# A change to a kernel

A Trainium2 kernel in raw Bass. Each change is traced through the code before it is run; then its result is given, and at the end why.

## The inputs

From the reference program:

~~~python
kernel_name = 'mk_seq_postln_d1_jaxref_r4_309a5f'
~~~

The reference program's inputs, by name, type and shape:

~~~text
L0_attn_x: float32 [8, 512, 256]
L0_attn_in_proj_w: float32 [512, 256]
L0_attn_in_proj_b: float32 [512]
L0_attn_conv_w: float32 [256, 1, 4]
L0_attn_conv_b: float32 [256]
L0_attn_bc_w: float32 [32, 256]
L0_attn_bc_b: float32 [32]
L0_attn_dt_w: float32 [256, 256]
L0_attn_dt_b: float32 [256]
L0_attn_A_log: float32 [256, 16]
L0_attn_D: float32 [256]
L0_attn_out_w: float32 [256, 256]
L0_attn_out_b: float32 [256]
L0_attn_ln_g: float32 [256]
L0_attn_ln_b: float32 [256]
L0_ffn_router_weight: float32 [8, 256]
L0_ffn_router_bias: float32 [8]
L0_ffn_gate_up_proj: float32 [8, 1024, 256]
L0_ffn_gate_up_proj_bias: float32 [8, 1024]
L0_ffn_down_proj: float32 [8, 256, 512]
L0_ffn_down_proj_bias: float32 [8, 256]
~~~

## The kernel

This version passes the check below. Parts that the changes do not touch are left out, as marked.

~~~python
from contextlib import ExitStack
import numpy as np
import concourse.bass as bass
from concourse import mybir
F32 = mybir.dt.float32
F32R = mybir.dt.float32r
BF16 = mybir.dt.bfloat16
U32 = mybir.dt.uint32
I32 = mybir.dt.int32
ALU = mybir.AluOpType
ACT = mybir.ActivationFunctionType
AX = mybir.AxisListType
P = 128
SEQS, LEN, D = 8, 512, 256
TOKENS = SEQS * LEN
STATE, TAPS = 16, 4
HALVES = D // P
CHPG = P // STATE
GROUPS = D // CHPG
QUADS = GROUPS // 4
SLOTS = GROUPS // 2
TT = LEN // P
EPS = 1e-5
E, TOPK, INNER = 8, 4, 512
# ... lines 25 to 30 left out
CH = INNER // P
KD = D // P
W_GU, W_D, W_B = KD * 2 * INNER, CH * D, 2 * CH + D
W_ALL = W_GU + W_D + W_B
class Seq:
    def __init__(self, half, off):
        self.off, self.half = off, half
        self.n = 2 * half + off
        self.p = off % 2
        self.use = half + off // 2
    def at(self, d):
        return Seq(self.half, self.off + d)
class Round:
    FIRST, LAST = -1, SEQS + 1
    LOOP = range(3, SEQS - 1)
    def __init__(self, seq, like):
        self.s, self.like = seq, like
        self.a = like + 1 < SEQS
# ... lines 49 to 58 stand in the diff
        per = len(self.blocks()) // 2
        return k % 2, k // 2 + 1 + (0 if isinstance(self.s.half, int) else per * (self.s.n - self.like))
def rounds(eng):
    lo, hi = Round.LOOP.start, Round.LOOP.stop
    for i in range(Round.FIRST, lo):
# ... lines 64 to 88 left out
PLANNED = TILES + 2
CONSTANTS = constants()
class Steps:
    def __init__(self, eng, sem, use, per):
        self.eng, self.sem, self.base, self.per, self.k = eng, sem, use * per, per, 0
    def then(self, ins):
        self.k += 1
        ins.then_inc(self.sem, 1)
        self.eng.wait_ge(self.sem, self.base + self.k)
    def last(self, ins):
        self.k += 1
        ins.then_inc(self.sem, 1)
# ... lines 101 to 104 left out
def build(nc, ctx, ins, out):
    def sem(name):
        return ctx.enter_context(nc.semaphore(name))
    def sb(name, *shape, dt=F32, at=ctx):
        return at.enter_context(nc.sbuf_tensor(name, [P, *shape], dt))
    def ps(name, cols, at=ctx):
        return at.enter_context(nc.psum_tensor(name, [P, cols], F32))
    queues = nc.dram_tensor("queues", [E * QUEUE + TILE, ROW], F32).ap()
    total = nc.dram_tensor("total", [TOKENS + TILE, D], F32).ap()
    total_rows = total[0:TOKENS, :].rearrange("(s t p) d -> s p t d", t=TT, p=P)
    out_rows = out.rearrange("s (t p) d -> s p t d", p=P)
    ident = sb("ident", P)
    base = sb("base", E)
    c_queue = sb("c_queue", E)
    c_spill = sb("c_spill", SUBS)
    scrap = sb("scrap", 2)
    neg_half = sb("neg_half", TT)
    one = ctx.enter_context(ExitStack())
    NW = 2 * D + D + D + 2 * STATE
    IN, DT_, OUT, BC = 0, 2 * D, 3 * D, 4 * D
    w_hi = sb("w_hi", KD, NW, dt=F32R, at=one)
    w_lo = sb("w_lo", KD, NW, dt=F32R, at=one)
    bc_hi = sb("bc_hi", KD, 2, P, dt=F32R, at=one)
    bc_lo = sb("bc_lo", KD, 2, P, dt=F32R, at=one)
    pick = sb("pick", 8, P, dt=F32R, at=one)
    gather = sb("gather", 4, 32, at=one)
# ... lines 131 to 133 left out
    rate = sb("rate", GROUPS, at=one)
# ... lines 135 to 137 left out
    skip = sb("skip", HALVES, at=one)
# ... lines 139 to 143 left out
    ln_b = sb("ln_b", D, at=one)
    b_router = sb("b_router", E, at=one)
    before = sb("before", P, dt=BF16, at=one)
# ... lines 147 to 156 left out
    xc = [sb(f"xc{i}", HALVES, LEN, at=one) for i in range(2)]
# ... lines 158 to 160 left out
    relu = sb("relu", HALVES, LEN, at=one)
    expo = sb("expo", HALVES, LEN, at=one)
    rest = sb("rest", HALVES, LEN, at=one)
    dt_st = [sb(f"dt_st{i}", 2 * HALVES, LEN, dt=F32R, at=one) for i in range(2)]
# ... lines 165 to 172 stand in the diff
    y_lo = sb("y_lo", HALVES, LEN, dt=F32R, at=one)
# ... lines 174 to 179 stand in the diff
    logp = x1t
    lg = sb("lg", TT, E, at=one)
    cmp = sb("cmp", 2, TT, E, E, at=one)
    rank = sb("rank", TT, E, at=one)
# ... lines 184 to 186 left out
    den = sb("den", 2, TT, at=one)
    place = sb("place", TT, E, at=one)
    spot = sb("spot", TT, TOPK, E, at=one)
    spot_sum = sb("spot_sum", TT, TOPK, at=one)
# ... lines 191 to 199 stand in the diff
    bank_full = [sem(f"bank_full{i}") for i in range(2)]
    bank_read = [sem(f"bank_read{i}") for i in range(2)]
    s_xt_hi, s_xt_lo, s_silu, s_xc_hi, s_xc_lo = (sem(n) for n in ("s_xt_hi", "s_xt_lo", "s_silu", "s_xc_hi", "s_xc_lo"))
    s_exp, s_log, s_rest0, s_rest, s_sum, s_dt, s_u = (sem(n) for n in ("s_exp", "s_log", "s_rest0", "s_rest", "s_sum", "s_dt", "s_u"))
# ... lines 204 to 218 stand in the diff
        loads.append((to, src))
    for k, to in enumerate((raw_w0, raw_w1)):
        for name, at, n in (("w_in_t", IN, 2 * D), ("w_dt_t", DT_, D), ("w_out_t", OUT, D), ("w_bc_t", BC, 2 * STATE)):
            load(to[:, at:at + n], ins[name][k * P:(k + 1) * P, :])
# ... lines 223 to 247 left out
    def after(eng, s, n):
        if not isinstance(n, int) or n > 0:
            eng.wait_ge(s, n)
    def pair_of(t):
        quad = t // 2
        return quad, quad // 4, quad % 4, (2 * (t % 2), 2 * (t % 2) + 1)
    def flat(ap):
        return ap.rearrange("p a b -> p (a b)")
# ... lines 256 to 259 left out
    def pe_stage1(pe):
# ... lines 261 to 266 left out
        def product(out, hi, lo, rhs_hi, rhs_lo, stop=True):
            for k in range(KD):
                for n, (a, b) in enumerate(((hi, rhs_hi), (hi, rhs_lo), (lo, rhs_hi))):
                    mm = pe.matmul(out, a(k), b(k), start=(k == 0 and n == 0),
                                   stop=(k == KD - 1 and n == 2 and stop))
            return mm
        def weight(at, n, part):
            return lambda k: part[:, k, at:at + n]
        def project(r, m):
            bank, done = block(r, f"in{m}")
            if m == 0:
                pe.wait_ge(s_xt_hi, r.s.at(1).n + 1)
                pe.wait_ge(s_xt_lo, r.s.at(1).n + 1)
            at = IN + m * P
            product(bank[:, :], weight(at, P, w_hi), weight(at, P, w_lo),
                    lambda k: xt_hi[:, k, :], lambda k: xt_lo[:, k, :]).then_inc(done, 1)
        def convolve(r, h):
            bank, done = block(r, f"cv{h}")
            src, n = r.block(f"in{h}")
            pe.wait_ge(bank_read[src], n)
            for j in range(TAPS):
                mm = pe.matmul(bank[:, :], taps[:, TAPS * h + j, :], xpad[:, h, j:j + LEN],
                               start=(j == 0), stop=(j == TAPS - 1))
            mm.then_inc(done, 1)
        def from_xc(r, name, hi, lo):
            bank, done = block(r, name)
            if name == "dt0":
# ... lines 294 to 301 stand in the diff
                pe.wait_ge(s_lo, s.n + 1)
# ... lines 303 to 322 stand in the diff
            bank, done = block(r, f"o{b}")
            s = r.s.at(-1)
            if b == 0:
                pe.wait_ge(s_y_hi, s.n + 1)
                pe.wait_ge(s_y_lo, s.n + 1)
            for i in range(2):
                to = bank[:, i * D:(i + 1) * D]
# ... lines 330 to 333 left out
                mm = pe.matmul(to, ones_r[0:1, :], bo_lo[0:1, :], start=False, stop=True)
            mm.then_inc(done, 1)
        def transpose_rows(r, k):
            bank, done = block(r, f"tr{k}")
            s = r.s.at(-2)
            pe.wait_ge(s_x1, s.n + 1)
            for t in range(TT):
                mm = pe.transpose(bank[:, t * P:(t + 1) * P], rows[s.p][:, t, k * P:(k + 1) * P], ident[:, :])
            mm.then_inc(done, 1)
        def route(r):
            bank, done = block(r, "rt")
# ... lines 345 to 347 left out
            for t in range(TT):
                for k in range(KD):
                    mm = pe.matmul(bank[:, t * E:(t + 1) * E], x1t[:, k, t * P:(t + 1) * P], wr[:, k, :],
                                   start=(k == 0), stop=(k == KD - 1))
            mm.then_inc(done, 1)
        def count(r):
            bank, done = block(r, "cnt")
# ... lines 355 to 357 left out
            for t in range(TT):
                n = TT - t
                mm = pe.matmul(bank[:, (t + 1) * E:(TT + 1) * E], ones[:, :],
                               chosen[:, t:t + 1, :].broadcast_to([P, n, E]), start=False, stop=(t == TT - 1),
                               skip_group_check=True)
# ... lines 363 to 396 stand in the diff
            s = r.s.at(1)
            bank, done = full(act, r, f"in{m}")
            if m == 2:
                after(act, s_y, s.n - 1)
            to = xpad[:, m, TAPS - 1:TAPS - 1 + LEN] if m < 2 else sg[s.p][:, m - 2, :]
            act.activation(to, bank[:, :], ACT.Identity, bias=b_in[:, m:m + 1]).then_inc(done, 1)
        def store_conv(r, h):
            s = r.s.at(1)
            bank, done = full(act, r, f"cv{h}")
            after(act, s_skip, 2 * (s.n - 1))
# ... lines 407 to 413 stand in the diff
            act.activation(flat(sg[s.p][:, :, :]), flat(sg[s.p][:, :, :]), ACT.Silu).then_inc(s_silu, 1)
        def split_xc(r):
            s = r.s.at(1)
            act.wait_ge(s_silu, 2 * s.n + 1)
            act.activation(flat(xc_hi[:, :, :]), flat(xc[s.p][:, :, :]), ACT.Copy).then_inc(s_xc_hi, 1)
        def store_dt(r, h):
            bank, done = full(act, r, f"dt{h}")
            if h == 0:
                after(act, s_lo, r.s.at(1).n)
            act.activation(relu[:, h, :], bank[:, :], ACT.Relu, bias=b_dt[:, h:h + 1])
            act.activation(expo[:, h, :], bank[:, :], ACT.Abs, bias=b_dt[:, h:h + 1]).then_inc(done, 1)
        def softplus(r):
# ... lines 426 to 428 left out
            act.activation(flat(expo[:, :, :]), flat(expo[:, :, :]), ACT.Exp, scale=-1.0).then_inc(s_exp, 1)
# ... lines 430 to 432 left out
            act.activation(flat(logp[:, :, :]), flat(expo[:, :, :]), ACT.Ln, bias=1.0).then_inc(s_log, 1)
        def store_bc(r, i):
            s = r.s.at(1)
            bank, done = full(act, r, ("bb", "cc")[i])
            after(act, s_read, SLOTS * (s.n - 1))
            to = (b_rep, c_rep)[i][s.p]
            act.activation(to[:, :], bank[:, :], ACT.Identity, bias=b_bc[:, i:i + 1]).then_inc(done, 1)
        def split_scan_inputs(r):
            s = r.s.at(1)
            act.wait_ge(s_dt, s.n + 1)
            act.wait_ge(s_u, s.n + 1)
            after(act, s_pu, SLOTS * (s.n - 1))
            for st, src in ((dt_st, expo), (u_st, relu)):
# ... lines 446 to 459 stand in the diff
            act.wait_ge(s_y, s.n + 1)
            after(act, s_x1, s.n)
# ... lines 462 to 468 stand in the diff
            s = r.s.at(-1)
# ... lines 470 to 475 stand in the diff
            act.activation(x1t[:, k, :], bank[:, :], ACT.Copy).then_inc(done, 1)
        def router_exp(r):
# ... lines 478 to 512 stand in the diff
    def dve_setup(dve):
        dve.wait_ge(s_const, SETUP)
        dve.memset(neg_half[:, :], -0.5)
        dve.tensor_copy(w_hi[:, 0, :], raw_w0)
# ... lines 517 to 519 left out
        dve.tensor_copy(flat(pick[:, :, :]), raw_pick).then_inc(s_set_dve, 1)
# ... lines 521 to 523 left out
        dve.tensor_tensor(bo_lo[0:1, :], b_out, bo_hi[0:1, :].bitcast(F32), ALU.subtract)
        for i in range(HALVES * TAPS):
            dve.tensor_scalar(taps[:, i, :], ident[:, :], tap[:, i:i + 1], None, ALU.mult)
        for h in range(2):
            dve.memset(xpad[:, h, 0:TAPS - 1], 0.0)
            dve.memset(decay[h][:, :, 0:1], 0.0)
            dve.memset(rows[h][:, :, :], 0.0)
        dve.memset(chosen[:, :, :], 0.0)
        dve.tensor_copy(before[:, :], c_before)
        dve.tensor_copy(ones[:, :], c_ones).then_inc(s_set_dve, 1)
        dve.wait_ge(s_set_dve, 2)
        for k in range(KD):
            for part, to in ((w_hi, bc_hi), (w_lo, bc_lo)):
                for i in range(2):
                    src = part[:, k, BC + STATE * i:BC + STATE * (i + 1)].bitcast(F32)
                    dve.tensor_copy(to[:, k, i, :].rearrange("p (r n) -> p r n", n=STATE),
                                    src.unsqueeze(1).broadcast_to([P, CHPG, STATE]))
        dve.wait_ge(s_set_act, 1)
        dve.tensor_scalar(rate[:, :], rate[:, :], -1.0, None, ALU.mult).then_inc(s_set_dve, 1)
    def dve_stage1(dve):
# ... lines 544 to 551 stand in the diff
               .then_inc(s_xt_lo, 1)
        def split_xc(r):
            s = r.s.at(1)
            dve.wait_ge(s_xc_hi, s.n + 1)
            dve.tensor_tensor(flat(xc_lo[:, :, :]), flat(xc[s.p][:, :, :]), f32(flat(xc_hi[:, :, :])), ALU.subtract)\
               .then_inc(s_xc_lo, 1)
        def softplus_rest(r):
            s = r.s.at(1)
            dve.wait_ge(s_exp, s.n + 1)
            dve.tensor_scalar(flat(rest[:, :, :]), flat(expo[:, :, :]), 1.0, -1.0, ALU.add, ALU.add).then_inc(s_rest0, 1)
            dve.wait_ge(s_log, s.n + 1)
            dve.tensor_tensor(flat(relu[:, :, :]), flat(relu[:, :, :]), flat(logp[:, :, :]), ALU.add).then_inc(s_sum, 1)
        def scan_inputs(r):
# ... lines 565 to 567 left out
            dve.tensor_tensor(flat(expo[:, :, :]), flat(relu[:, :, :]), flat(rest[:, :, :]), ALU.add).then_inc(s_dt, 1)
            dve.wait_ge(s_dt, s.n + 1)
            dve.tensor_tensor(flat(relu[:, :, :]), flat(expo[:, :, :]), flat(xc[s.p][:, :, :]), ALU.mult).then_inc(s_u, 1)
        def split_scan_inputs(r):
            s = r.s.at(1)
            dve.wait_ge(s_hi, s.n + 1)
            for st, src in ((dt_st, expo), (u_st, relu)):
                dve.tensor_tensor(st[s.p][64:128, 0::2, :], src[0:64, :, :], f32(st[s.p][0:64, 0::2, :]), ALU.subtract)
                last = dve.tensor_tensor(st[s.p][0:64, 1::2, :], src[64:128, :, :], f32(st[s.p][64:128, 1::2, :]),
                                         ALU.subtract)
            last.then_inc(s_lo, 1)
        def weigh_inputs(r, t):
            s = r.s
# ... lines 581 to 599 stand in the diff
            dve.wait_ge(s_skip, 2 * s.n + 2)
            dve.tensor_tensor(flat(y[:, :, :]), flat(y[:, :, :]), flat(sg[s.p][:, :, :]), ALU.mult).then_inc(s_y, 1)
        def split_y(r):
            s = r.s.at(-1)
# ... lines 604 to 606 left out
        def add_input(r, b):
            s = r.s.at(-1)
            bank, done = full(dve, r, f"o{b}")
            if b == 0:
                dve.wait_ge(s_x, 16 * (s.n + 1))
            dve.tensor_tensor(flat(z[:, 2 * b:2 * b + 2, :]), bank[:, :], flat(x[:, 2 * b:2 * b + 2, :]), ALU.add)\
               .then_inc(done, 1)
        def statistics(steps, which):
            for t in range(TT):
                last = dve.bn_stats(stats[:, which, t, :], z[:, t, :])
            steps.then(last)
            dve.memset(scrap[:, 0:1], 0.0)
# ... lines 619 to 625 stand in the diff
            dve.wait_ge(bank_read[bank], n)
            bank, n = r.block("o0")
            dve.wait_ge(bank_read[bank], n)
# ... lines 629 to 655 stand in the diff
            bank, done = full(dve, r, "rt")
            steps = Steps(dve, s_route, s.n, ROUTE_STEPS)
            dve.tensor_tensor(lg[:, :, :], bank[:, 0:TT * E].rearrange("p (t e) -> p t e", e=E),
                              b_router[:, :].unsqueeze(1).broadcast_to([P, TT, E]), ALU.add).then_inc(done, 1)
# ... lines 660 to 670 left out
            dve.tensor_scalar(chosen[:, 0:TT, :], rank[:, :, :], float(TOPK), None, ALU.is_lt).then_inc(s_chosen, 1)
# ... lines 672 to 674 left out
        def weigh_experts(r, steps):
            s = r.s.at(-2)
            dve.wait_ge(s_rexp, 2 * s.n + 2)
            dve.wait_ge(s_chosen, s.n + 1)
            steps.then(dve.tensor_tensor(ex[:, :, :], ex[:, :, :], chosen[:, 0:TT, :], ALU.mult))
            steps.then(dve.tensor_reduce(den[:, 0, :], ex[:, :, :], AX.X, ALU.add))
            steps.then(dve.reciprocal(den[:, 1, :], den[:, 0, :]))
            dve.tensor_tensor(rows[s.p][:, :, COL_WEIGHT:COL_WEIGHT + E], ex[:, :, :],
                              den[:, 1, :].unsqueeze(2).broadcast_to([P, TT, E]), ALU.mult)
            steps.then(dve.tensor_copy(rows[s.p][:, :, COL_TOKEN].bitcast(I32), token[:, :]))
            steps.then(dve.tensor_scalar(token[:, :], token[:, :], float(LEN), None, ALU.add))
        def places(r, steps):
            s = r.s.at(-2)
            bank, done = full(dve, r, "cnt")
            steps.then(dve.tensor_tensor(place[:, :, :], bank[:, 0:TT * E].rearrange("p (t e) -> p t e", e=E),
                                         base[:, :].unsqueeze(1).broadcast_to([P, TT, E]), ALU.add))
            dve.tensor_tensor(base[:, :], base[:, :], bank[:, TT * E:(TT + 1) * E], ALU.add).then_inc(done, 1)
            steps.then(dve.tensor_tensor(spot[:, :, :, :], rank[:, :, :].unsqueeze(2).broadcast_to([P, TT, TOPK, E]),
                                         slot[:, :, :].unsqueeze(1).broadcast_to([P, TT, TOPK, E]), ALU.is_equal))
            steps.then(dve.tensor_tensor(spot[:, :, :, :], spot[:, :, :, :],
                                         place[:, :, :].unsqueeze(2).broadcast_to([P, TT, TOPK, E]), ALU.mult))
# ... lines 696 to 701 stand in the diff
                    weigh_inputs(r, t)
                if t == 0 and r.c:
# ... lines 704 to 743 stand in the diff
            quad, _, _, tiles = pair_of(t)
# ... lines 745 to 761 stand in the diff
            pool.tensor_tensor(rest[:, :, :], expo[:, :, :], rest[:, :, :], ALU.subtract).then_inc(s_rest, 1)
        def scatter(r, some):
            s = r.s.at(-2)
            if 0 in some:
                pool.wait_ge(s_index, s.n + 1)
                after(pool, s_scrap, s.n)
                pool.tensor_tensor(scrap[:, 1:2], neg_half[:, 0:1], neg_half[:, 0:1], ALU.mult).then_inc(s_scrap, 1)
            for i in some:
                pool.indirect_dma_start(queues, bass.IndirectOffsetOnAxis(ap=index[s.p][:, i:i + 1], axis=0),
                                        rows[s.p][:, i // TOPK, :], None).then_inc(s_scat[s.p], 16)
        for r in rounds(pool):
            for t in range(SLOTS):
                if t == 0 and r.c:
                    read_state(r.s.at(-1), SLOTS - 1)
                if t > 0 and r.b:
                    read_state(r.s, t - 1)
# ... lines 778 to 790 stand in the diff
        def load_sequence(s):
            after(sp, s_xt_lo, s.n)
            sp.dma_start(xt[:, :, :], ins["x_t"][bass.ds(s.n, 1), :, :].rearrange("s (k p) l -> (s p) k l", p=P))\
              .then_inc(s_xt, 16)
# ... lines 795 to 799 left out
    with nc.Block() as block:
        @block.tensor
        def _(pe):
            pe_stage1(pe)
        @block.scalar
        def _(act):
            act_stage1(act)
        @block.vector
        def _(dve):
            dve_stage1(dve)
        @block.gpsimd
        def _(pool):
            pool_stage1(pool)
        @block.sync
        def _(sp):
            sp_stage1(sp)
            for i in range(2):
                sp.wait_ge(s_total[i], 16 * (SEQS // 2))
                sp.wait_ge(s_scat[i], 16 * TT * TOPK * (SEQS // 2))
# ... lines 819 to 845 left out
    bias = [sb(f"bias{i}", 2, CH, at=two) for i in range(2)]
# ... lines 847 to 863 left out
    s_scrap2 = sem("s_scrap2")
    s_tload, s_plan, s_tables, s_pad = sem("s_tload"), sem("s_plan"), sem("s_tables"), sem("s_pad")
    s_w = [sem(f"s_w{i}") for i in range(2)]
    s_rows = [sem(f"s_rows{i}") for i in range(2)]
    s_wh, s_wl, s_bias = sem("s_wh"), sem("s_wl"), sem("s_bias")
    s_tr, s_xh, s_xl = sem("s_tr"), sem("s_xh"), sem("s_xl")
    s_gu, s_g, s_up, s_prod, s_sig, s_a, s_ah, s_al = (sem(n) for n in ("s_gu", "s_g", "s_up", "s_prod", "s_sig", "s_a", "s_ah", "s_al"))
    s_down, s_o, s_scaled_o, s_tok, s_share = (sem(n) for n in ("s_down", "s_o", "s_scaled_o", "s_tok", "s_share"))
    s_add = [sem(f"s_add{i}") for i in range(2)]
    ADDS = 16 * SUBS
    LAG = 2
    def plan(dve):
        dve.wait_ge(s_tload, 16)
        steps = Steps(dve, s_plan, 0, 15)
# ... lines 878 to 889 left out
        for i, edge in enumerate((upto, first)):
            last = dve.tensor_tensor(past[:, i, :, :], edge[:, :].unsqueeze(1).broadcast_to([P, PLANNED, E]),
# ... lines 892 to 909 left out
        dve.memset(scrap[:, 0:1], 0.0).then_inc(s_tables, 1)
    def last_pair(eng):
        return eng.value_load(pairs_i[0:1, 0:1], min_val=TOKENS * TOPK // TILE // 2 - 1, max_val=TILES // 2 - 1)
    def tiles(eng, last_p):
# ... lines 914 to 918 left out
    def pe_stage2(pe):
        pe.wait_ge(s_tables, 1)
        last_p = last_pair(pe)
        def transpose_tile(t):
            pe.wait_ge(s_rows[t.p], 16 * (t.use + 1))
            after(pe, s_xl, KD * t.n)
            for k in range(KD):
                for a in range(SUBS):
                    mm = pe.transpose(p_x[k][:, a * P:(a + 1) * P], xq[t.p][:, a, k * P:(k + 1) * P], ident[:, :])
                mm.then_inc(s_tr, 1)
        def up_projection(t, i):
# ... lines 930 to 934 left out
            for to, at in ((p_g[i % 2], i * P), (p_up[i % 2], INNER + i * P)):
                for k in range(KD):
                    c = k * 2 * INNER + at
                    for m, (w, v) in enumerate(((wh, xh), (wh, xl), (wl, xh))):
                        mm = pe.matmul(to[:, :], w[t.p][:, c:c + P], v[t.p][:, k, :],
                                       start=(k == 0 and m == 0), stop=(k == KD - 1 and m == 2))
            mm.then_inc(s_gu, 1)
        def down_projection(t, i):
# ... lines 943 to 949 left out
            for a in range(SUBS):
                to = p_o[a // 2][:, (a % 2) * D:(a % 2 + 1) * D]
                for m, (v, w) in enumerate(((ah, wh), (ah, wl), (al, wh))):
                    mm = pe.matmul(to, v[:, i, a * P:(a + 1) * P], w[t.p][:, c:c + D],
                                   start=(i == 0 and a % 2 == 0 and m == 0), stop=(i == CH - 1 and m == 2),
                                   skip_group_check=True)
            mm.then_inc(s_down, 1)
# ... lines 957 to 969 left out
    def act_stage2(act):
        act.wait_ge(s_tables, 1)
        last_p = last_pair(act)
        def copy_weights(t, part):
            if part == 0:
                act.wait_ge(s_w[t.p], 16 * (t.use + 1))
# ... lines 976 to 985 left out
        def sigmoid(t, i):
# ... lines 987 to 989 left out
            act.activation(sig[i % 2][:, :], gate_v[i % 2][:, :], ACT.Sigmoid, scale=ALPHA).then_inc(s_sig, 1)
# ... lines 991 to 999 left out
        def weigh_output(t):
            act.wait_ge(s_share, t.n + 1)
            for a in range(SUBS):
                if a % 2 == 0:
                    act.wait_ge(s_o, 2 * t.n + a // 2 + 1)
                last = act.activation(o_v[t.p][:, a, :], o_v[t.p][:, a, :], ACT.Copy, scale=share[t.p][:, a:a + 1])
# ... lines 1006 to 1239 left out
def kernel(**inputs):
# ... lines 1241 to 1273 left out
    ins = {k: nc.dram_tensor(f"in_{k}", a.shape, mybir.dt.from_np(a.dtype), kind="ExternalInput").ap()
# ... lines 1275 to 1279 left out
~~~

## The check

Each version is built for the chip and then run in the instruction-level simulator with its race detector on. The run must end, and the outputs must be finite and agree with the reference within bounds. A version can fail by a data race, a semaphore race, a deadlock, NaN or inf, wrong values, a read of memory that it has not written, or a refusal by the build. The simulator fills memory that was never written with NaN and refuses most reads of bytes that still belong to an earlier tile. The race detector takes semaphore waits and drains, with what follows from them, as order. Queue order serves between TensorE's matmuls and transposes, except in the row-tile case below; on another engine it does not order a compute instruction's write after an earlier compute instruction's read, whatever the distance. It also counts as data races, when nothing orders them, two engines on one PSUM bank and 32-partition quadrant, reads included; two matmuls from different row tiles of one tiling mode into one bank and quadrant; and two Pool instructions in which different Q7 cores both read or both write the same 16 partitions, the cores being counted from each operand's start partition. A wait on an engine's compute instruction covers its earlier compute instructions. Most reads of SBUF or PSUM bytes last written under another tensor's name are refused, padding included.

## Change 1, to the kernel above

~~~diff
--- before.py
+++ after.py
@@ -49,10 +49,12 @@
         self.b = 0 <= like < SEQS
         self.c = 0 <= like - 1 < SEQS
         self.d = 0 <= like - 2 < SEQS
+        self.next_a = like + 2 < SEQS
+        self.next_b = 0 <= like + 1 < SEQS
     def blocks(self):
         d, a, c = self.d, self.a, self.c
-        return (["tr0", "tr1", "rt"] * d + ["in0", "in1", "cv0", "cv1", "in2", "in3"] * a + ["cnt"] * d
-                + ["o0", "o1"] * c + ["dt0", "dt1", "bb", "cc"] * a)
+        return (["tr0", "tr1"] * d + ["in0"] * a + ["rt"] * d + ["in1", "in2", "cv0", "cv1"] * a + ["cnt"] * d
+                + ["in3"] * a + ["o0", "o1"] * c + ["dt0", "dt1", "bb", "cc"] * a)
     def block(self, name):
         before = sum(len(Round(Seq(0, i), i).blocks()) for i in range(Round.FIRST, self.like))
         k = before + self.blocks().index(name)
@@ -165,8 +167,8 @@
     u_st = [sb(f"u_st{i}", 2 * HALVES, LEN, dt=F32R, at=one) for i in range(2)]
     b_rep = [sb(f"b_rep{i}", LEN, at=one) for i in range(2)]
     c_rep = [sb(f"c_rep{i}", LEN, at=one) for i in range(2)]
-    decay = [sb(f"decay{i}", 4, LEN, at=one) for i in range(2)]
-    state = [sb(f"state{i}", 2, LEN, at=one) for i in range(2)]
+    decay = [sb(f"decay{i}", 2, LEN, at=one) for i in range(2)]
+    state = [sb(f"state{i}", 2, LEN, at=one) for i in range(4)]
     read = [sb(f"read{i}", 4, LEN, at=one) for i in range(2)]
     y = sb("y", HALVES, LEN, at=one)
     y_hi = sb("y_hi", HALVES, LEN, dt=F32R, at=one)
@@ -174,6 +176,7 @@
     z = sb("z", TT, D, at=one)
     stats = sb("stats", 2, TT, 6, at=one)
     mv = sb("mv", 2, TT, 2, at=one)
+    neg_mean = sb("neg_mean", 2, TT, at=one)
     rstd = sb("rstd", 2, TT, at=one)
     rows = [sb(f"rows{i}", TT, ROW, at=one) for i in range(2)]
     x1t = sb("x1t", KD, LEN, at=one)
@@ -191,9 +194,9 @@
     index = [sb(f"index{i}", TT * TOPK, dt=U32, at=one) for i in range(2)]
     pone = ctx.enter_context(ExitStack())
     p_bank = [ps(f"p_bank{i}", 512, at=pone) for i in range(2)]
-    p_dt = ps("p_dt", 512, at=pone)
-    p_u = [ps(f"p_u{i}", 1024, at=pone) for i in range(2)]
-    p_y = ps("p_y", 512, at=pone)
+    p_dt = [ps(f"p_dt{i}", LEN, at=pone) for i in range(2)]
+    p_u = ps("p_u", 2 * LEN, at=pone)
+    p_y = [ps(f"p_y{i}", LEN, at=pone) for i in range(2)]
     s_const, s_raw = sem("s_const"), sem("s_raw")
     s_set_dve, s_set_act, s_set_pool = sem("s_set_dve"), sem("s_set_act"), sem("s_set_pool")
     s_xt, s_x = sem("s_xt"), sem("s_x")
@@ -204,15 +207,15 @@
     s_hi, s_lo = sem("s_hi"), sem("s_lo")
     s_pdt, s_pu, s_decay, s_bu, s_state, s_read, s_quad = (sem(n) for n in ("s_pdt", "s_pu", "s_decay", "s_bu", "s_state", "s_read", "s_quad"))
     s_skip, s_y, s_y_hi, s_y_lo = (sem(n) for n in ("s_skip", "s_y", "s_y_hi", "s_y_lo"))
-    s_norm, s_rstd, s_xb, s_scaled, s_x1 = (sem(n) for n in ("s_norm", "s_rstd", "s_xb", "s_scaled", "s_x1"))
+    s_norm, s_rstd, s_normed1, s_scaled, s_x1 = (sem(n) for n in ("s_norm", "s_rstd", "s_normed1", "s_scaled", "s_x1"))
     s_route, s_rexp, s_chosen, s_index = (sem(n) for n in ("s_route", "s_rexp", "s_chosen", "s_index"))
     s_scrap = sem("s_scrap")
     s_scat = [sem(f"s_scat{i}") for i in range(2)]
     s_total = [sem(f"s_total{i}") for i in range(2)]
-    NORM_STEPS, ROUTE_STEPS = 8, 13
+    NORM_STEPS, ROUTE_STEPS = 7, 13
     raw = read[0][:, :, :].rearrange("p a b -> p (a b)")
     raw_w0, raw_w1 = raw[:, 0:NW], read[1][:, :, :].rearrange("p a b -> p (a b)")[:, 0:NW]
-    raw_pick = decay[0][:, 0:2, :].rearrange("p a b -> p (a b)")
+    raw_pick = decay[0][:, :, :].rearrange("p a b -> p (a b)")
     c_before, c_ones, b_out = state[0][:, 0, 0:P], state[0][:, 0, P:2 * P], state[0][0:1, 0, 2 * P:2 * P + D]
     loads = []
     def load(to, src):
@@ -294,8 +297,7 @@
                 pe.wait_ge(s_xc_hi, r.s.at(1).n + 1)
                 pe.wait_ge(s_xc_lo, r.s.at(1).n + 1)
             product(bank[:, :], hi, lo, lambda k: xc_hi[:, k, :], lambda k: xc_lo[:, k, :]).then_inc(done, 1)
-        def replicate(r, t):
-            s = r.s
+        def replicate(s, t):
             quad, half, j, tiles = pair_of(t)
             if t == 0:
                 pe.wait_ge(s_hi, s.n + 1)
@@ -303,20 +305,20 @@
             q = 2 * half + t % 2
             for i, c in enumerate(tiles):
                 which = j + 4 * (c % 2)
-                after(pe, s_decay, GROUPS * s.n + 2 * t + i)
-                pe.matmul(p_dt[:, :], pick[:, which, :], dt_st[s.p][:, q, :], start=True, stop=True).then_inc(s_pdt, 1)
+                after(pe, s_decay, GROUPS * s.n + 2 * t + i - 1)
+                pe.matmul(p_dt[i][:, :], pick[:, which, :], dt_st[s.p][:, q, :], start=True, stop=True).then_inc(s_pdt, 1)
                 if i == 0:
-                    after(pe, s_state, SLOTS * s.n + t - 1)
-                mm = pe.matmul(p_u[t % 2][:, i * LEN:(i + 1) * LEN], pick[:, which, :], u_st[s.p][:, q, :],
+                    after(pe, s_bu, SLOTS * s.n + t)
+                mm = pe.matmul(p_u[:, i * LEN:(i + 1) * LEN], pick[:, which, :], u_st[s.p][:, q, :],
                                start=True, stop=True)
             mm.then_inc(s_pu, 1)
         def sum_states(s, quad):
             half, j = quad // 4, quad % 4
             pe.wait_ge(s_read, SLOTS * s.n + 2 * quad + 2)
             if j == 0:
-                after(pe, s_skip, 2 * s.n + half)
+                after(pe, s_skip, 2 * s.n + half - 1)
             for c in range(4):
-                mm = pe.matmul(p_y[32 * c:32 * c + 32, :], gather[:, j, :], read[quad % 2][:, c, :],
+                mm = pe.matmul(p_y[half][32 * c:32 * c + 32, :], gather[:, j, :], read[quad % 2][:, c, :],
                                start=(j == 0), stop=(j == 3))
             mm.then_inc(s_quad, 1)
         def project_out(r, b):
@@ -363,34 +365,44 @@
             mm.then_inc(done, 1)
         for r in rounds(pe):
             for t in range(SLOTS):
-                if r.b:
-                    replicate(r, t)
+                if r.b and t < SLOTS - 1:
+                    replicate(r.s, t + 1)
+                if r.next_b and t == SLOTS - 1:
+                    replicate(r.s.at(1), 0)
                 if t in (0, 2) and r.c:
                     sum_states(r.s.at(-1), QUADS - 2 + t // 2)
                 if t >= 4 and t % 2 == 0 and r.b:
                     sum_states(r.s, t // 2 - 2)
-                if r.d and t in (0, 1):
-                    transpose_rows(r, t)
-                if r.d and t == 2:
+                if r.d and t == 0:
+                    transpose_rows(r, 0)
+                    transpose_rows(r, 1)
+                if r.a and t == 0:
+                    project(r, 0)
+                if r.d and t == 1:
                     route(r)
-                if r.a and 2 <= t <= 5:
-                    for name in {2: ("in0",), 3: ("in1", "cv0"), 4: ("cv1", "in2"), 5: ("in3",)}[t]:
-                        project(r, int(name[2])) if name[0] == "i" else convolve(r, int(name[2]))
+                if r.a and t == 2:
+                    project(r, 1)
+                    project(r, 2)
+                if r.a and t in (3, 4):
+                    convolve(r, t - 3)
                 if r.d and t == 5:
                     count(r)
+                if r.a and t == 5:
+                    project(r, 3)
                 if r.c and t in (6, 7):
                     project_out(r, t - 6)
+                if r.a and t == 8:
+                    for i in range(HALVES):
+                        at = DT_ + i * P
+                        from_xc(r, f"dt{i}", weight(at, P, w_hi), weight(at, P, w_lo))
                 if r.a and t in (9, 10):
-                    from_xc(r, f"dt{t - 9}", weight(DT_ + (t - 9) * P, P, w_hi), weight(DT_ + (t - 9) * P, P, w_lo))
-                if r.a and t in (11, 12):
-                    i = t - 11
+                    i = t - 9
                     from_xc(r, ("bb", "cc")[i], lambda k: bc_hi[:, k, i, :], lambda k: bc_lo[:, k, i, :])
     def act_stage1(act):
         act.wait_ge(s_const, SETUP)
         act.activation(rate[:, :], rate[:, :], ACT.Exp).then_inc(s_set_act, 1)
         act.wait_ge(s_set_dve, SET_DVE)
-        def split_x(r):
-            s = r.s.at(1)
+        def split_x(s):
             act.wait_ge(s_xt, 16 * (s.n + 1))
             act.activation(flat(xt_hi[:, :, :]), flat(xt[:, :, :]), ACT.Copy).then_inc(s_xt_hi, 1)
         def store_in(r, m):
@@ -407,7 +419,7 @@
             act.activation(xc[s.p][:, h, :], bank[:, :], ACT.Identity, bias=b_conv[:, h:h + 1]).then_inc(done, 1)
         def silu(r):
             s = r.s.at(1)
-            for name in ("in3", "cv1"):
+            for name in ("in3", "cv0", "cv1"):
                 bank, n = r.block(name)
                 act.wait_ge(bank_read[bank], n)
             act.activation(flat(xc[s.p][:, :, :]), flat(xc[s.p][:, :, :]), ACT.Silu).then_inc(s_silu, 1)
@@ -446,14 +458,13 @@
                 act.activation(st[s.p][0:64, 0::2, :], src[0:64, :, :], ACT.Copy)
                 last = act.activation(st[s.p][64:128, 1::2, :], src[64:128, :, :], ACT.Copy)
             last.then_inc(s_hi, 1)
-        def decays(r, t):
-            s = r.s
+        def decays(s, t):
             quad, half, j, tiles = pair_of(t)
-            after(act, s_state, SLOTS * s.n + t - 3)
+            after(act, s_state, SLOTS * s.n + t - 1)
             for i, c in enumerate(tiles):
                 act.wait_ge(s_pdt, GROUPS * s.n + 2 * t + i + 1)
                 g = 16 * half + j + 4 * c
-                act.activation(decay[quad % 2][:, c, 1:LEN], p_dt[:, 1:LEN], ACT.Exp, scale=rate[:, g:g + 1])\
+                act.activation(decay[t % 2][:, i, 1:LEN], p_dt[i][:, 1:LEN], ACT.Exp, scale=rate[:, g:g + 1])\
                    .then_inc(s_decay, 1)
         def split_y(r):
             s = r.s.at(-1)
@@ -462,7 +473,7 @@
             act.activation(flat(y_hi[:, :, :]), flat(y[:, :, :]), ACT.Copy).then_inc(s_y_hi, 1)
         def load_x(r):
             s = r.s
-            after(act, s_norm, NORM_STEPS * (s.n - 1) + 5)
+            after(act, s_norm, NORM_STEPS * (s.n - 1) + 4)
             act.dma_start(x[:, :, :], ins["x"][bass.ds(s.n, 1), :, :].rearrange("s (t p) d -> (s p) t d", p=P))\
                .then_inc(s_x, 16)
         def start_total(r):
@@ -470,6 +481,17 @@
             act.wait_ge(s_x1, s.n + 1)
             act.dma_start(total_rows[bass.ds(s.n, 1), :, :, :].rearrange("s p t d -> (s p) t d"),
                           rows[s.p][:, :, 0:D]).then_inc(s_total[s.p], 16)
+        def apply_norm(s, which, to, done):
+            act.wait_ge(s_rstd, 4 * s.n + 2 * which + 2)
+            for t in range(TT):
+                last = act.activation(to[:, t, 0:D], z[:, t, :], ACT.Identity, bias=neg_mean[:, which, t:t + 1],
+                                      scale=rstd[:, which, t:t + 1])
+            last.then_inc(done, 1)
+        def second_norm(r):
+            s = r.s.at(-1)
+            after(act, s_scat[s.p], 16 * TT * TOPK * s.use)
+            after(act, s_total[s.p], 16 * s.use)
+            apply_norm(s, 1, rows[s.p], s_x1)
         def store_x1t(r, k):
             bank, done = full(act, r, f"tr{k}")
             act.wait_ge(s_sum, SEQS if not r.a else r.s.n + 1)
@@ -478,35 +500,49 @@
             s = r.s.at(-2)
             act.wait_ge(s_rexp, 2 * s.n + 1)
             act.activation(flat(ex[:, :, :]), flat(ex[:, :, :]), ACT.Exp).then_inc(s_rexp, 1)
+        split_x(Seq(0, 0))
         for r in rounds(act):
             for t in range(SLOTS):
-                if r.b:
-                    decays(r, t)
-                if r.a and t == 0:
-                    split_x(r)
-                if r.d and t in (0, 1):
-                    store_x1t(r, t)
-                if r.a and 2 <= t <= 5:
-                    for name in {2: ("in0",), 3: ("in1", "cv0"), 4: ("cv1", "in2"), 5: ("in3",)}[t]:
-                        store_in(r, int(name[2])) if name[0] == "i" else store_conv(r, int(name[2]))
-                if r.d and t == 4:
+                if r.b and t < SLOTS - 1:
+                    decays(r.s, t + 1)
+                if r.next_b and t == SLOTS - 1:
+                    decays(r.s.at(1), 0)
+                if r.d and t == 0:
+                    store_x1t(r, 0)
+                    store_x1t(r, 1)
+                if r.a and t == 1:
+                    store_in(r, 0)
+                if r.d and t == 3:
                     router_exp(r)
+                if r.a and t == 2:
+                    store_in(r, 1)
+                    store_in(r, 2)
+                if r.a and t in (3, 4):
+                    store_conv(r, t - 3)
+                if r.a and t == 5:
+                    store_in(r, 3)
                 if r.c and t == 5:
                     split_y(r)
                 if r.a and t == 6:
                     silu(r)
-                if r.a and t == 7:
                     split_xc(r)
-                if r.a and t in (9, 10):
-                    store_dt(r, t - 9)
-                if r.a and t == 10:
+                if r.a and t == 8:
+                    store_dt(r, 0)
+                    store_dt(r, 1)
+                if r.a and t == 9:
                     softplus(r)
-                if r.a and t in (11, 12):
-                    store_bc(r, t - 11)
+                if r.c and t == 9:
+                    apply_norm(r.s.at(-1), 0, z, s_normed1)
+                if r.a and t in (10, 11):
+                    store_bc(r, t - 10)
+                if r.c and t == 12:
+                    second_norm(r)
                 if r.a and t == 13:
                     split_scan_inputs(r)
                 if r.b and t == 13:
                     load_x(r)
+                if r.next_a and t == 14:
+                    split_x(r.s.at(2))
                 if r.c and t == 14:
                     start_total(r)
     SET_DVE = 3
@@ -544,8 +580,7 @@
         dve_setup(dve)
         def f32(ap):
             return ap.bitcast(F32)
-        def split_x(r):
-            s = r.s.at(1)
+        def split_x(s):
             dve.wait_ge(s_xt_hi, s.n + 1)
             after(dve, s_xc_hi, s.n)
             dve.tensor_tensor(flat(xt_lo[:, :, :]), flat(xt[:, :, :]), f32(flat(xt_hi[:, :, :])), ALU.subtract)\
@@ -581,19 +616,18 @@
             if t == 0:
                 dve.wait_ge(s_hi, s.n + 1)
             dve.wait_ge(s_pu, SLOTS * s.n + t + 1)
-            u = p_u[t % 2][:, :].rearrange("p (a b) -> p a b", a=2)
-            dve.tensor_tensor(u, u, b_rep[s.p][:, :].unsqueeze(1).broadcast_to([P, 2, LEN]), ALU.mult).then_inc(s_bu, 1)
+            after(dve, s_read, SLOTS * s.n + t - 3)
+            u = p_u[:, :].rearrange("p (a b) -> p a b", a=2)
+            dve.tensor_tensor(state[t % 4][:, :, :], u, b_rep[s.p][:, :].unsqueeze(1).broadcast_to([P, 2, LEN]), ALU.mult).then_inc(s_bu, 1)
         def scan(s, t):
-            quad, _, _, tiles = pair_of(t)
             n = SLOTS * s.n + t
             dve.wait_ge(s_bu, n + 1)
             dve.wait_ge(s_decay, 2 * n + 2)
-            after(dve, s_read, n - 1)
-            dve.tensor_tensor_scan(flat(state[t % 2][:, :, :]), flat(decay[quad % 2][:, tiles[0]:tiles[0] + 2, :]),
-                                   p_u[t % 2][:, :], 0.0, ALU.mult, ALU.add).then_inc(s_state, 1)
+            dve.tensor_tensor_scan(flat(state[t % 4][:, :, :]), flat(decay[t % 2][:, :, :]),
+                                   flat(state[t % 4][:, :, :]), 0.0, ALU.mult, ALU.add).then_inc(s_state, 1)
         def skip_path(s, h):
             dve.wait_ge(s_quad, QUADS * s.n + 4 * h + 4)
-            dve.scalar_tensor_tensor(y[:, h, :], xc[s.p][:, h, :], skip[:, h:h + 1], p_y[:, :], ALU.mult, ALU.add)\
+            dve.scalar_tensor_tensor(y[:, h, :], xc[s.p][:, h, :], skip[:, h:h + 1], p_y[h][:, :], ALU.mult, ALU.add)\
                .then_inc(s_skip, 1)
         def gate(r):
             s = r.s.at(-1)
@@ -619,7 +653,8 @@
             for t in range(TT):
                 last = dve.bn_aggr(mv[:, which, t, :], stats[:, which, t, :])
             steps.then(last)
-            steps.then(dve.tensor_scalar(mv[:, which, :, 1], mv[:, which, :, 1], EPS, None, ALU.add))
+            dve.tensor_scalar(mv[:, which, :, 1], mv[:, which, :, 1], EPS, None, ALU.add)
+            steps.then(dve.tensor_scalar(neg_mean[:, which, :], mv[:, which, :, 0], -1.0, None, ALU.mult))
         def norm_start(r):
             s = r.s.at(-1)
             bank, n = r.block("o1")
@@ -629,27 +664,11 @@
             steps = Steps(dve, s_norm, s.n, NORM_STEPS)
             statistics(steps, 0)
             return steps
-        def norm_apply(r, steps):
-            s = r.s.at(-1)
-            dve.wait_ge(s_rstd, 2 * s.n + 1)
-            for t in range(TT):
-                last = dve.tensor_scalar(z[:, t, :], z[:, t, :], mv[:, 0, t, 0:1], rstd[:, 0, t:t + 1],
-                                         ALU.subtract, ALU.mult)
-            steps.then(last)
         def residual(r, steps):
             s = r.s.at(-1)
             dve.wait_ge(s_scaled, s.n + 1)
             steps.then(dve.tensor_tensor(flat(z[:, :, :]), flat(z[:, :, :]), flat(x[:, :, :]), ALU.add))
             statistics(steps, 1)
-        def second_norm(r, steps):
-            s = r.s.at(-1)
-            dve.wait_ge(s_rstd, 2 * s.n + 2)
-            after(dve, s_scat[s.p], 16 * TT * TOPK * s.use)
-            after(dve, s_total[s.p], 16 * s.use)
-            for t in range(TT):
-                last = dve.tensor_scalar(rows[s.p][:, t, 0:D], z[:, t, :], mv[:, 1, t, 0:1], rstd[:, 1, t:t + 1],
-                                         ALU.subtract, ALU.mult)
-            last.then_inc(s_x1, 1)
             assert steps.k == steps.per, steps.k
         def rank_experts(r):
             s = r.s.at(-2)
@@ -696,6 +715,7 @@
             steps.then(dve.tensor_reduce(spot_sum[:, :, :], spot[:, :, :, :], AX.X, ALU.add))
             assert steps.k == steps.per, steps.k
             dve.tensor_copy(index[s.p][:, :], flat(spot_sum[:, :, :])).then_inc(s_index, 1)
+        split_x(Seq(0, 0))
         for r in rounds(dve):
             for t in range(SLOTS):
                 if r.b:
@@ -704,40 +724,36 @@
                     scan(r.s.at(-1), SLOTS - 1)
                 if t > 0 and r.b:
                     scan(r.s, t - 1)
-                if r.a and t == 0:
-                    split_x(r)
-                if r.d and t == 3:
+                if r.d and t == 2:
                     route_steps = rank_experts(r)
                 if r.c and t == 3:
                     skip_path(r.s.at(-1), 1)
-                if r.c and t == 4:
+                if r.c and t == 3:
                     gate(r)
+                if r.d and t == 4:
+                    weigh_experts(r, route_steps)
                 if r.c and t == 5:
                     split_y(r)
-                if r.d and t == 5:
-                    weigh_experts(r, route_steps)
+                if r.d and t == 6:
+                    places(r, route_steps)
+                if r.a and t == 7:
+                    split_xc(r)
                 if r.c and t in (7, 8):
                     add_input(r, t - 7)
-                if r.a and t == 8:
-                    split_xc(r)
                 if r.c and t == 8:
                     norm_steps = norm_start(r)
-                if r.c and t == 9:
-                    norm_apply(r, norm_steps)
-                if r.d and t == 6:
-                    places(r, route_steps)
+                if r.a and t == 10:
+                    softplus_rest(r)
                 if r.b and t == 11:
                     skip_path(r.s, 0)
                 if r.c and t == 11:
                     residual(r, norm_steps)
-                if r.a and t == 11:
-                    softplus_rest(r)
-                if r.c and t == 12:
-                    second_norm(r, norm_steps)
                 if r.a and t == 12:
                     scan_inputs(r)
-                if r.a and t == 14:
+                if r.a and t == 13:
                     split_scan_inputs(r)
+                if r.next_a and t == 15:
+                    split_x(r.s.at(2))
     def pool_stage1(pool):
         pool.wait_ge(s_set_dve, SET_DVE)
         def read_state(s, t):
@@ -745,17 +761,21 @@
             n = SLOTS * s.n + t
             pool.wait_ge(s_state, n + 1)
             after(pool, s_quad, QUADS * s.n + quad - 1)
-            pool.tensor_tensor(read[quad % 2][:, tiles[0]:tiles[0] + 2, :], state[t % 2][:, :, :],
+            pool.tensor_tensor(read[quad % 2][:, tiles[0]:tiles[0] + 2, :], state[t % 4][:, :, :],
                                c_rep[s.p][:, :].unsqueeze(1).broadcast_to([P, 2, LEN]), ALU.mult).then_inc(s_read, 1)
         def power(s, which):
-            pool.wait_ge(s_norm, NORM_STEPS * s.n + (3 if which == 0 else 8))
+            pool.wait_ge(s_norm, NORM_STEPS * s.n + (3 if which == 0 else 7))
             pool.tensor_tensor(rstd[:, which, :], mv[:, which, :, 1], neg_half[:, :], ALU.pow).then_inc(s_rstd, 1)
+            pool.wait_ge(s_rstd, 4 * s.n + 2 * which + 1)
+            pool.tensor_tensor(neg_mean[:, which, :], neg_mean[:, which, :], rstd[:, which, :], ALU.mult)\
+                .then_inc(s_rstd, 1)
         def scale(r):
             s = r.s.at(-1)
-            pool.tensor_tensor(x[:, :, :], x[:, :, :], ln_b[:, :].unsqueeze(1).broadcast_to([P, TT, D]), ALU.add)
-            pool.wait_ge(s_norm, NORM_STEPS * s.n + 4)
+            pool.wait_ge(s_normed1, s.n + 1)
             pool.tensor_tensor(z[:, :, :], z[:, :, :], ln_g[:, :].unsqueeze(1).broadcast_to([P, TT, D]), ALU.mult)\
                 .then_inc(s_scaled, 1)
+        def add_offset(r):
+            pool.tensor_tensor(x[:, :, :], x[:, :, :], ln_b[:, :].unsqueeze(1).broadcast_to([P, TT, D]), ALU.add)
         def softplus_rest(r):
             s = r.s.at(1)
             pool.wait_ge(s_rest0, s.n + 1)
@@ -778,13 +798,15 @@
                 if r.c and t == 8:
                     power(r.s.at(-1), 0)
                 if r.c and t == 9:
+                    add_offset(r)
+                if r.c and t == 10:
                     scale(r)
+                if r.a and t == 11:
+                    softplus_rest(r)
                 if r.c and t == 11:
                     power(r.s.at(-1), 1)
-                if r.a and t == 11:
-                    softplus_rest(r)
-                if r.d and t >= 12:
-                    scatter(r, range(4 * (t - 12), 4 * (t - 12) + 4))
+                if r.d and t >= 8:
+                    scatter(r, range(2 * (t - 8), 2 * (t - 8) + 2))
     def sp_stage1(sp):
         for to, src in loads:
             sp.dma_start(to, src).then_inc(s_const, 16)
~~~

### Trace

1. Hunks in order.
   - `Round`: new flags `next_a`, `next_b`; `blocks()` reordered.
   - Buffers: `decay` 4 to 2 rows, `state` 2 to 4 buffers, new `neg_mean`.
   - PSUM: `p_dt` x2, `p_u` x1 (two banks), `p_y` x2.
   - Semaphores: `s_xb` replaced by `s_normed1`; `NORM_STEPS` 7.
   - PE: `replicate` one slot ahead, new slots for blocks.
   - ACT: `split_x(s)`, `decays(s, t)`, `apply_norm`, `second_norm`, `load_x` threshold 4.
   - DVE: product into `state[t % 4]`, in-place scan, norm application removed, slots moved.
   - Pool: `power` makes two `s_rstd` increments, `scale` split from `add_offset`, scatter two per slot from slot 8.

2. Block order. A full round is tr0, tr1, in0, rt, in1, in2, cv0, cv1, cnt, in3, o0, o1, dt0, dt1, bb, cc: 16 blocks, 8 per bank, as before. PE issues tr0, tr1, in0 (slot 0), rt (1), in1, in2 (2), cv0, cv1 (3, 4), cnt then in3 (5), o0, o1 (6, 7), dt0, dt1 (8), bb, cc (9, 10). The orders agree.

3. Space. PSUM is 2 + 2 + 2 + 2 = 8 banks of 2 KiB, which the Trainium skill (PSUM page) gives as the whole. SBUF: `decay` loses 8 KiB, `state` gains 8 KiB, `neg_mean` adds 32 bytes before any padding. `raw_pick` needs 8 * 128 = 1024 words and `decay[0]` has 1024. This fits.

4. Replication one slot ahead. Before `p_dt[i]` of tile t, PE waits `s_decay` at 32n + 2t + i - 1. At t=1, i=0 that is 32n + 1, which is decay (0, 0), the reader of the same bank. At t=1, i=1 it is 32n + 2, decay (0, 1). `p_u` waits `s_bu` at 16n + t, the product of t-1. At t=0 of the next sequence the waits are 32n' - 1 and 16n', reached by `decays(r.s, 15)` in slot 14 and `weigh_inputs` in slot 15. Counts and banks are right.

5. Decay and state reuse. `decays` waits `s_state` at 16n + t - 1, which means scan t-2 has finished with `decay[t % 2]`. `weigh_inputs` waits `s_read` at 16n + t - 3, which means read t-4 has finished with `state[t % 4]`. The scan waits `s_bu` n + 1 before reading the product in place. Column 0 of each decay row stays at the zero from setup, since ACT writes only `1:LEN`. Closed.

6. `p_y[half]`: PE waits `s_skip` 2n + half - 1. Half 0 gives 2n - 1, skip path (s-1, 0); half 1 gives 2n, skip path (s-1, 1). Each names its own bank's last reader.

7. Normalization counts. `statistics` makes steps 1, 2, 3; `residual` makes 4, then 5, 6, 7. Pool waits 3 and 7; `load_x` waits 4, the last read of `x`. `power` raises `s_rstd` to 4n+1, 4n+2, 4n+3, 4n+4, and ACT waits 4n+2 and 4n+4. The variance addition carries no increment, but the following `neg_mean` step on DVE covers it.

8. Is `add_offset` ordered behind the load of `x` and its DVE reads? Pool passed `s_norm` 3 in slot 8, and DVE reached that after `s_x` and both `add_input` calls. Then `s_scaled` covers both Pool instructions for `residual`. Closed.

9. ACT now reads `z` in `second_norm` and DVE overwrites `z` in the next round. In round 8 `r.b` is false, so `s_hi` does not help. However `scan(r.s.at(-1), 15)` waits on decays that ACT issued in slots 13 and 14 of the earlier round, after `second_norm` in slot 12. A wait on these decays covers earlier ACT compute instructions. DVE's weight write into `rows` waits `s_rexp`, which ACT raises after its own `s_scat` and `s_total` waits.

10. Possible cycle: ACT slot 2 `store_in(r, 2)` waits `s_y` for the gate that DVE runs in slot 3. Up to that gate DVE needs decay 2 (ACT slot 1), replication 3 (PE slot 2, issued first), and quad 7 of the previous sequence (PE slot 2, before in1). None needs ACT past `decays(r.s, 3)`. No cycle. Later, ACT slot 9 needs Pool slot 8 and DVE slot 8; Pool slot 10 needs ACT slot 9; DVE slot 11 needs Pool slot 10; ACT slot 12 needs Pool slot 11. These run forward too.

11. Scatter: slots 8 to 15 issue 8 * 2 = 16 = TT * TOPK, after `places` in slot 6. The count matches.

12. The new flags against the loop. `LOOP = range(3, SEQS - 1)` is rounds 3, 4, 5, 6, and the diff does not alter it. `block()` tests `isinstance(self.s.half, int)` and otherwise adds `per * (self.s.n - self.like)`, so looped rounds have a register `half` and a fixed integer `like`. The parity is `off % 2`, so one body holds fixed odd and even rounds and runs for several trips. The body of `rounds` past its first loop is left out, but one body must stand for both 4 and 6.

13. Old flags over rounds 3 to 6: `a` needs like + 1 < 8, true for all; `b`, `c`, `d` are true for all. `next_b` needs like + 1 < 8, also true for all. `next_a` needs like + 2 < 8: true for 3, 4, 5 and false for 6. Thus it is not uniform across the loop that the code folds.

14. With like 3 and 4 in the body, round 6 runs as like 4, and `if r.next_a and t == 14: split_x(r.s.at(2))` is issued for sequence 8. ACT then waits `s_xt` at 16 * 9 = 144. Each `load_sequence` adds 16, and `ins["x_t"]` has 8 sequences, so valid loads end at 128. The calling lines in `sp_stage1` are left out and unchanged; the passing code splits only sequences 0 to 7 (`split_x` under `r.a`).

15. If the body instead carried like 5 and 6, round 4 would skip the split of sequence 6. PE in round 5 would wait `s_xt_hi` 7 with too few increments. That too would stop, so either representative leads to a wait that cannot be met.

16. Consequence for the first case: ACT stops in round 6, slot 14, before `start_total` and before `decays(r.s.at(1), 0)` in slot 15. DVE waits for `s_decay` of sequence 7, then Pool and PE stop behind it. DVE's slot 15 `split_x(8)` waits `s_xt_hi` 9 as well.

17. Weighing. The state ring and norm handoff close on printed waits, and the orders of the reordered banks agree. The fault met first is the ninth `split_x`, certain on every schedule given a folded loop body. The remaining uncertainty is the unprinted rest of `rounds`. The forecast is a hang on `s_xt`.

Verdict before the run: it deadlocks (chance of passing: 7 in 100).

### Result

The version deadlocked.

~~~text
DeadlockException: Deadlock detected!
simulate(): machine quiescent with 30 timeline(s) still parked — deadlock:
  The program has branches, so an instruction said to be still to come may never run.
  Core 0: ACT is stuck at I-3151 (Activation, kernel.py:407): s_xt (Sem105) is 128 and must be >= 144. Everything found on this core that adds to it has run; SP I-5799 (DMACopy, kernel.py:815) is the 
~~~

## Trying a fix

Steps 12 to 14 found this fault. ACT's parked activation, kernel.py:407, wants `s_xt` (Sem105) at 144 = 16 * 9, while eight loads end at 128: the ninth `split_x`. SP's I-5799 belongs to its own DMA line, where the message is cut. Ending `LOOP` at 5 makes `next_a` uniform, for DVE's split too.

~~~diff
--- before.py
+++ after.py
@@ -43,5 +43,5 @@
 class Round:
     FIRST, LAST = -1, SEQS + 1
-    LOOP = range(3, SEQS - 1)
+    LOOP = range(3, SEQS - 3)
     def __init__(self, seq, like):
         self.s, self.like = seq, like
~~~

Rounds 3 and 4 remain in the folded body, and both really have `next_a`. Rounds 5 and 6 then take their own flags, so 5 splits sequence 7 and 6 splits nothing. The start, the parity and the even length of the loop are kept. The unprinted rest of `rounds` likely follows `lo` and `hi`, but a one-trip loop is new to it. A race or a wrong value hidden behind the hang is the other risk. Chance of passing: 79 in 100.

The patched version passed the check.

The run confirms that the hang is gone and nothing hidden behind it showed; the patched version was not run on a chip. The patch cures the fault: no split asks for a ninth sequence. It keeps every overlap of the change, but takes rounds 5 and 6 out of the folded body. That `rounds` follows `lo` and `hi`, with one trip left, was a guess at left-out lines, which the pass supports.

## Why change 1 failed

The deciding rule comes from the code: a flag read at build time must hold one value over all the rounds that one round of the folded body stands for, such as 4 and 6. The passing kernel was safe because its most demanding upper flag, `a`, is still true for round 6: 6 + 1 < 8. A chip would likely hang too (not run): the wait has no producer, and the Trainium skill's page on debugging hangs lists unsatisfiable semaphore waits as a cause.

The trace in hindsight. The forecast of a hang on `s_xt` was right, with the real cause; steps 13 and 14 decided it. Step 16 is false in "DVE waits for `s_decay` of sequence 7, then Pool and PE stop behind it". DVE's `split_x(r.s.at(2))` in slot 15 comes before that scan, so DVE waits first on `s_xt_hi` at 9. PE's tile 1 of sequence 7 waits directly on ACT's `s_decay`, 32 * 7 + 1 = 225. Pool does stop behind DVE: its read of tile 15 of sequence 6 waits for the scan that DVE issues after that split. Step 12 rested on the left-out body of `rounds`; the message supports its reading that the body carried `next_a` true into round 6, and so picks step 14 over step 15. The patched version fits that reading as well.

To carry over. When a change adds a look-ahead flag to rounds folded into a runtime loop, evaluate it at each folded round, the last included, and compare the largest sequence it requests with the number loaded.
